# A change to a kernel

A Trainium2 kernel in Tile. Each change is traced through the code before it is run; then its result is given, and at the end why.

## The inputs

From the reference program:

~~~python
kernel_name = 'mk_decoder_preln_d1_seqx_r8_d90bc3'
~~~

The reference program's inputs, by name, type and shape:

~~~text
x: float32 [64, 64, 128]
ctx_1024: float32 [64, 64, 128]
L0_attn_W_DQ: float32 [128, 32]
L0_attn_b_DQ: float32 [32]
L0_attn_W_UQ: float32 [32, 1024]
L0_attn_b_UQ: float32 [1024]
L0_attn_W_DKV: float32 [128, 32]
L0_attn_b_DKV: float32 [32]
L0_attn_W_UK: float32 [32, 1024]
L0_attn_b_UK: float32 [1024]
L0_attn_W_UV: float32 [32, 1024]
L0_attn_b_UV: float32 [1024]
L0_attn_W_QR: float32 [32, 256]
L0_attn_b_QR: float32 [256]
L0_attn_W_KR: float32 [128, 32]
L0_attn_b_KR: float32 [32]
L0_attn_W_O: float32 [1024, 128]
L0_attn_b_O: float32 [128]
L0_xattn_Wg: float32 [128, 8]
L0_xattn_bg: float32 [8]
L0_xattn_W1: float32 [8, 128, 512]
L0_xattn_b1: float32 [8, 512]
L0_xattn_W2: float32 [8, 512, 128]
L0_xattn_b2: float32 [8, 128]
L0_ffn_gate_w: float32 [32, 128]
L0_ffn_gate_bias: float32 [32]
L0_ffn_w_gate: float32 [32, 64, 128]
L0_ffn_w_up: float32 [32, 64, 128]
L0_ffn_w_down: float32 [32, 128, 64]
L0_ffn_sh_gate: float32 [128, 128]
L0_ffn_sh_up: float32 [128, 128]
L0_ffn_sh_down: float32 [128, 128]
~~~

## The kernel

This version passes the check below.

~~~python
import math
from contextlib import ExitStack
import concourse.bass as bass
import concourse.tile as tile
from concourse import mybir
from concourse.masks import make_identity
from concourse._compat import with_exitstack
F32 = mybir.dt.float32
F32R = mybir.dt.float32r
BF16 = mybir.dt.bfloat16
I32 = mybir.dt.int32
U32 = mybir.dt.uint32
DRAM = bass.MemoryType.DRAM
AF = mybir.ActivationFunctionType
ALU = mybir.AluOpType
AX = mybir.AxisListType
PSUM = bass.MemoryType.PSUM
P = 128
D = 128
B, S = 64, 64
TOK = B * S
TB = 512
NBLK = TOK // TB
NB = TB // S
NT = TB // P
NTT = TOK // P
H = 8
NQ = H // 2
DC = 32
DK = DC + 1
KA = DC + 2 * DK
HG = 3
NG = (H + HG - 1) // HG
EX = 8
TOPK = 2
XT = 512
XC = XT // P
NX = (TOPK * TOK + EX * (XT - 1)) // XT
FC = 4
ER = 32
NCH = ER // 2
GR = 8
EPS = 1e-5
NEVER = -3.0e38
@with_exitstack
def decoder_kernel(ctx: ExitStack, tc: tile.TileContext, a: dict, out: bass.AP):
    nc = tc.nc
    wp = ctx.enter_context(tc.tile_pool(name="weights", bufs=1))
    sm = ctx.enter_context(tc.tile_pool(name="small", bufs=1))
    dram = ctx.enter_context(tc.tile_pool(name="dram", bufs=1, space=DRAM))
    def load(pool, name, shape, src=None, eng=None):
        t = pool.tile(shape, F32, tag=name, name=name)
        (eng or nc.sync).dma_start(out=t, in_=a[name] if src is None else src)
        return t
    def in_tiles(ap, blk):
        return ap[blk * TB : (blk + 1) * TB, :].rearrange("(n p) d -> p n d", p=P)
    xs = wp.tile([P, NTT, D], F32, tag="xs", name="xs")
    def xblk(blk):
        return xs[:, blk * NT : (blk + 1) * NT, :]
    nc.sync.dma_start(out=xblk(0), in_=in_tiles(a["x"], 0))
    ident = wp.tile([P, P], F32, tag="ident", name="ident")
    make_identity(nc, ident)
    neg_half = wp.tile([P, NT], F32, tag="neg_half", name="neg_half")
    nc.gpsimd.memset(neg_half, -0.5)
    def per_row(ap, shape):
        return ap.unsqueeze(ap.ndim).to_broadcast(shape)
    def pair(pool, name, shape):
        return [pool.tile(shape, F32R, tag=name + x, name=name + x) for x in "hl"]
    def split(hi, lo, src, hi_eng=None, lo_eng=None):
        if hi_eng is nc.vector:
            nc.vector.tensor_copy(hi, src)
        else:
            nc.scalar.copy(hi, src)
        (lo_eng or nc.vector).tensor_tensor(lo, src, hi, ALU.subtract)
    def mm3(out, w, x, start, stop):
        nc.tensor.matmul(out, lhsT=w[0], rhs=x[0], start=start, stop=False)
        nc.tensor.matmul(out, lhsT=w[0], rhs=x[1], start=False, stop=False)
        nc.tensor.matmul(out, lhsT=w[1], rhs=x[0], start=False, stop=stop)
    def moments(x):
        nt = x.shape[1]
        stats = sm.tile([P, NT, 6], F32, tag="stats", name="stats", bufs=2)
        mv = sm.tile([P, NT, 2], F32, tag="mv", name="mv", bufs=3)
        for n in range(nt):
            nc.vector.bn_stats(stats[:, n, :], x[:, n, :])
            nc.vector.bn_aggr(mv[:, n, :], stats[:, n, :])
        ve = sm.tile([P, NT], F32, tag="ve", name="ve", bufs=2)
        nc.vector.tensor_scalar(ve[:, 0:nt], mv[:, 0:nt, 1], EPS, None, ALU.add)
        rstd = sm.tile([P, NT], F32, tag="rstd", name="rstd", bufs=3)
        nc.gpsimd.tensor_tensor(rstd[:, 0:nt], ve[:, 0:nt], neg_half[:, 0:nt], ALU.pow)
        return mv, rstd
    def scaled(x, mv, rstd, pool, tag, bufs):
        xn = pool.tile([P, x.shape[1], D], F32, tag=tag, name=tag, bufs=bufs)
        for n in range(x.shape[1]):
            nc.vector.tensor_scalar(xn[:, n, :], x[:, n, :], mv[:, n, 0:1], rstd[:, n : n + 1], ALU.subtract, ALU.mult)
        return xn
    def scaled_act(x, mv, rstd, pool, tag, bufs):
        n = x.shape[1]
        off = sm.tile([P, NT], F32, tag="off", name="off", bufs=2)
        nc.vector.scalar_tensor_tensor(off[:, 0:n], mv[:, 0:n, 0], -1.0, rstd[:, 0:n], ALU.mult, ALU.mult)
        xn = pool.tile([P, n, D], F32, tag=tag, name=tag, bufs=bufs)
        for i in range(n):
            nc.scalar.activation(
                xn[:, i, :], x[:, i, :], AF.Identity, bias=off[:, i : i + 1], scale=rstd[:, i : i + 1]
            )
        return xn
    def transposed(src, ps, tag, cols=NT):
        pt = ps.tile([D, cols * P], F32, tag=tag, name="pt")
        for n in range(cols):
            nc.tensor.transpose(pt[:, n * P : (n + 1) * P], src[:, n, :], ident)
        return pt
    def transposed_back(yT, ps, tag, cols=NT):
        pt = ps.tile([P, cols, D], F32, tag=tag, name="pt")
        for n in range(cols):
            nc.tensor.transpose(pt[:, n, :], yT[:, n * P : (n + 1) * P], ident)
        return pt
    def drain(g):
        for _ in g:
            pass
    def together(main, n_main, side, n_side):
        done = 0
        for i, _ in enumerate(main):
            while side is not None and done < (i + 1) * n_side / n_main:
                if next(side, "end") == "end":
                    side = None
                done += 1
        if side is not None:
            drain(side)
    slots = dram.tile([NX * XT, D], F32, tag="slots", name="slots")
    results = dram.tile([NX * XT, D], F32, tag="results", name="results")
    xw = dram.tile([EX, P, 4, FC * P], F32, tag="xw", name="xw")
    slot = [wp.tile([P, NTT], U32, tag=f"slot{k}", name=f"slot{k}") for k in range(TOPK)]
    weight = [wp.tile([P, NTT], F32, tag=f"weight{k}", name=f"weight{k}") for k in range(TOPK)]
    expert = wp.tile([P, NX], I32, tag="expert", name="expert")
    tri = wp.tile([P, EX * EX], F32, tag="tri", name="tri")
    ctx_a = ExitStack()
    wa = ctx_a.enter_context(tc.tile_pool(name="attn_w", bufs=1))
    aa = ctx_a.enter_context(tc.tile_pool(name="attn_a", bufs=2))
    ps = ctx_a.enter_context(tc.tile_pool(name="ps_attn", bufs=2, space=PSUM))
    rt = ctx_a.enter_context(tc.tile_pool(name="route", bufs=1))
    ctx_p = ExitStack()
    prep = ctx_p.enter_context(tc.tile_pool(name="prep", bufs=1))
    w_in = load(wa, "w_in", [P, KA + P + 3])
    w_cq, w_z = w_in[:, 0:KA], w_in[:, KA : KA + P]
    b_cq, b_z, b_v = (w_in[:, KA + P + i : KA + P + i + 1] for i in range(3))
    w_qk = load(prep, "w_qk", [P, H * (KA + DC + 1)])
    w_uq = w_qk[:, 0 : H * KA].rearrange("p (h c) -> p h c", c=KA)
    w_uk = w_qk[:, H * KA : H * (KA + DC)].rearrange("p (h c) -> p h c", c=DC)
    b_uk = w_qk[:, H * (KA + DC) :]
    m = prep.tile([P, H, KA], F32, tag="m_f", name="m_f")
    for r in (DC, 3 * DC):
        nc.sync.dma_start(out=m[r : r + DC], in_=a["w_qr"])
    nc.sync.dma_start(out=xblk(1), in_=in_tiles(a["x"], 1))
    own = load(prep, "own", [HG * DK, HG])
    w_vo = load(prep, "w_vo", [P, H * (S + D + 1)])
    w_uv = w_vo[:, 0 : H * S].rearrange("p (h c) -> p h c", c=S)
    w_o = w_vo[:, H * S : H * (S + D)].rearrange("p (h c) -> p h c", c=D)
    b_uv = w_vo[:, H * (S + D) :]
    b_o = load(prep, "b_o", [1, D])
    m_hl = pair(wa, "m", [P, H, DK])
    ms_hl = pair(prep, "ms", [P, H, KA])
    vo = wa.tile([S + 1, NQ, D], F32, tag="vo", name="vo")
    b_k = wa.tile([HG * DK, NG], F32, tag="b_k", name="b_k")
    bs_k = prep.tile([KA, H], F32, tag="bs_k", name="bs_k")
    def groups():
        return [(g, HG * g, min(HG, H - HG * g)) for g in range(NG)]
    def prepare_keys():
        for i in range(2):
            hs = slice(i * H // 2, (i + 1) * H // 2)
            pm = ps.tile([DC, H // 2, KA], F32, tag="a", name="pm")
            for h in range(H // 2):
                g = i * H // 2 + h
                nc.tensor.matmul(pm[:, h, :], lhsT=w_uk[:, g, :], rhs=w_uq[:, g, :], start=True, stop=True)
            nc.vector.tensor_copy(m[0:DC, hs], pm)
            nc.scalar.copy(m[2 * DC : 3 * DC, hs], pm)
        split(*ms_hl, m)
        pb = ps.tile([KA, H], F32, tag="d", name="pbs")
        for h in range(H):
            nc.tensor.matmul(pb[:, h : h + 1], lhsT=w_uq[:, h, :], rhs=b_uk[:, h : h + 1], start=True, stop=True)
        nc.vector.tensor_copy(bs_k, pb)
    def prepare_more_keys():
        once = slice(DC, DC + DK)
        for t, ts in zip(m_hl, ms_hl):
            nc.gpsimd.tensor_copy(t, ts[:, :, once])
        w1q = prep.tile([P, H, DK], F32, tag="w1q", name="w1q")
        nc.gpsimd.tensor_copy(w1q, w_uq[:, :, once])
        pb = ps.tile([HG * DK, NG, HG], F32, tag="d", name="pb")
        for g, h, n in groups():
            nc.tensor.matmul(
                pb[0 : n * DK, g, 0:n], lhsT=w1q[:, h : h + n, :].rearrange("p h c -> p (h c)"),
                rhs=b_uk[:, h : h + n], start=True, stop=True,
            )
        for g, h, n in groups():
            t = prep.tile([HG * DK, HG], F32, tag="b_own", name="b_own", bufs=NG)
            nc.vector.tensor_tensor(t[0 : n * DK, 0:n], pb[0 : n * DK, g, 0:n], own[0 : n * DK, 0:n], ALU.mult)
            nc.vector.tensor_reduce(b_k[0 : n * DK, g : g + 1], t[0 : n * DK, 0:n], AX.X, ALU.add)
    def prepare_values():
        pv = ps.tile([S, NQ, D], F32, tag="a", name="pv")
        for q in range(NQ):
            for j in range(2):
                h = 2 * q + j
                nc.tensor.matmul(pv[:, q, :], lhsT=w_uv[:, h, :], rhs=w_o[:, h, :], start=j == 0, stop=j == 1)
        nc.scalar.copy(vo[0:S], pv)
        pb = ps.tile([1, D], F32, tag="d", name="pbx")
        for h in range(H):
            nc.tensor.matmul(pb, lhsT=b_uv[:, h : h + 1], rhs=w_o[:, h, :], start=h == 0, stop=False)
        for q in range(NQ):
            nc.tensor.matmul(pb, lhsT=b_v[0:S], rhs=vo[0:S, q, :], start=False, stop=q == NQ - 1)
        nc.vector.tensor_tensor(vo[S : S + 1, 0, :], pb, b_o, ALU.add)
    UB = 2
    units = [[0], [1]] + [[b, b + 1] for b in range(2, NBLK, UB)]
    cq2, zb2 = [], []
    kz2 = [wa.tile([KA, H, UB * NB, S], F32R, tag="kz0", name="kz0")]
    for k in range(2):
        cq2.append(wa.tile([KA, UB * NB, 2, S], F32R, tag=f"cq{k}", name=f"cq{k}"))
        zb2.append(wa.tile([P, UB * NB, 2, DC], F32, tag=f"zb{k}", name=f"zb{k}"))
    def blank(k, eng):
        eng.memset(cq2[k].bitcast(F32)[:, :, 1, :], 0.0)
        eng.memset(zb2[k], 0.0)
    az3 = [wa.tile([S + 1, NQ, P], F32, tag=f"az{k}", name=f"az{k}") for k in range(3)]
    def place(blk):
        return (0 if blk < 2 else blk // UB % 2), blk % UB * NB
    def keys(unit):
        n = len(unit)
        k, s0 = place(unit[0])
        cq, zb = cq2[k], zb2[k]
        xT = aa.tile([D, UB, TB], F32, tag="xT", name="xT", bufs=1)
        z = aa.tile([P, UB, TB], F32R, tag="z", name="z", bufs=1)
        for i, blk in enumerate(unit):
            x = xblk(blk)
            mv, rstd = moments(x)
            yield
            xn = scaled_act(x, mv, rstd, aa, "xn", 1)
            pt = transposed(xn, ps, "a")
            nc.scalar.copy(xT[:, i], pt)
            yield
            seqs = slice(s0 + i * NB, s0 + (i + 1) * NB)
            pq = ps.tile([KA, NB, S], F32, tag="a", name="pq")
            nc.tensor.matmul(pq.rearrange("p b t -> p (b t)"), lhsT=w_cq, rhs=xT[:, i], start=True, stop=True)
            nc.scalar.activation(cq[:, seqs, 0, :], pq, AF.Identity, bias=b_cq[0:KA])
            nc.vector.scalar_tensor_tensor(
                cq[0:DC, seqs, 0, :], pq[0:DC], b_cq[0:DC], cq[0:DC, seqs, 0, :], ALU.add, ALU.subtract
            )
            pz = ps.tile([P, TB], F32, tag="a", name="pz")
            nc.tensor.matmul(pz, lhsT=w_z, rhs=xT[:, i], start=True, stop=True)
            nc.scalar.activation(z[:, i], pz, AF.Identity, bias=b_z)
            nc.vector.scalar_tensor_tensor(z[S:P, i], pz[S:P], b_z[S:P], z[S:P, i], ALU.add, ALU.subtract)
            yield
            pv = ps.tile([P, NT, DC], F32, tag="d", name="pv")
            for t in range(NT):
                nc.tensor.matmul(
                    pv[:, t, :], lhsT=xT[:, i, t * P : (t + 1) * P], rhs=w_z[:, 0:DC], start=True, stop=True
                )
            for o in range(2):
                for j in range(2):
                    nc.scalar.copy(
                        zb[j * S : (j + 1) * S, s0 + i * NB + o : s0 + (i + 1) * NB : 2, j, :], pv[o * S : (o + 1) * S]
                    )
            yield
        if n == 1:
            kz = kz2[k]
            for h in range(H):
                pk = ps.tile([KA, NB, S], F32, tag="a", name="pks")
                o = pk.rearrange("p b t -> p (b t)")
                nc.tensor.matmul(o, lhsT=ms_hl[0][:, h, :], rhs=z[:, 0], start=True, stop=False)
                nc.tensor.matmul(o, lhsT=ms_hl[1][0:S, h, :], rhs=z[0:S, 0], start=False, stop=True)
                t = kz[:, h, s0 : s0 + NB, :]
                nc.scalar.activation(t, pk, AF.Identity, bias=bs_k[:, h : h + 1])
                r = slice(2 * DC, KA - 1)
                nc.vector.scalar_tensor_tensor(t[r], pk[r], bs_k[r, h : h + 1], t[r], ALU.add, ALU.subtract)
                if h % 2:
                    yield
            return
        kz = kz2[k]
        for g, h0, hn in groups():
            rows = hn * DK
            kk = [aa.tile([HG * DK, UB, TB], F32R, tag=f"kk{x}", name=f"kk{x}", bufs=3) for x in "hl"]
            for i in range(n):
                pk = ps.tile([HG * DK, TB], F32, tag="a", name="pk")
                w = [t[:, h0 : h0 + hn, :].rearrange("p h c -> p (h c)") for t in m_hl]
                nc.tensor.matmul(pk[0:rows], lhsT=w[0], rhs=z[:, i], start=True, stop=False)
                nc.tensor.matmul(pk[0:rows], lhsT=w[1][0:S], rhs=z[0:S, i], start=False, stop=True)
                b = b_k[0:rows, g : g + 1]
                nc.scalar.activation(kk[0][0:rows, i], pk[0:rows], AF.Identity, bias=b)
                nc.vector.scalar_tensor_tensor(
                    kk[1][0:rows, i], pk[0:rows], b, kk[0][0:rows, i], ALU.add, ALU.subtract
                )
                if i < n - 1:
                    yield
            seqs = slice(s0, s0 + n * NB)
            for j in range(hn):
                for r0, width, src in ((0, DC, kk[0]), (DC, DK, kk[0]), (DC + DK, DK, kk[1])):
                    nc.sync.dma_start(
                        out=kz[r0 : r0 + width, h0 + j, seqs, :].rearrange("c b t -> c (b t)").bitcast(F32),
                        in_=src[j * DK : j * DK + width, 0:n].rearrange("c i t -> c (i t)").bitcast(F32),
                    )
            yield
    scale = 1.0 / math.sqrt(D + DC)
    prs, ats, atTs, x_mv, xns = {}, {}, {}, {}, {}
    def scores(t):
        k, s0 = place(t // NT)
        s0 += t % NT * 2
        prs[t] = ps.tile([P, H, S], F32, tag="b", name="pr")
        for i in range(2):
            nc.tensor.matmul(
                prs[t], lhsT=cq2[k].rearrange("p b k t -> p (b k t)")[:, (2 * s0 + i) * S : (2 * s0 + i + 2) * S],
                rhs=kz2[k][:, :, s0 + i, :], start=i == 0, stop=i == 1,
            )
    def relative(t):
        shape = [P, H, S]
        pr = prs.pop(t)
        mx = sm.tile([P, H], F32, tag="amx", name="amx", bufs=2)
        nc.vector.tensor_reduce(mx, pr, AX.X, ALU.max)
        ats[t] = aa.tile(shape, F32, tag="at", name="at", bufs=4)
        nc.vector.tensor_tensor(ats[t], pr, per_row(mx, shape), ALU.subtract)
    def exponent(t):
        nc.scalar.activation(ats[t], ats[t], AF.Exp, scale=scale)
    def weighted(t):
        den = sm.tile([P, H], F32, tag="aden", name="aden", bufs=2)
        nc.vector.tensor_reduce(den, ats[t], AX.X, ALU.add)
        nc.vector.reciprocal(den, den)
        nc.gpsimd.tensor_tensor(ats[t], ats[t], per_row(den, [P, H, S]), ALU.mult)
    def turned(t):
        pt = ps.tile([P, NQ, P], F32, tag="c", name="pt_at")
        at = ats.pop(t)
        for q in range(NQ):
            nc.tensor.transpose(pt[:, q, :], at[:, 2 * q : 2 * q + 2, :].rearrange("p h t -> p (h t)"), ident)
        atTs[t] = aa.tile([P, NQ, P], F32, tag="atT", name="atT")
        nc.scalar.copy(atTs[t], pt)
    def values(t):
        k, s0 = place(t // NT)
        s0 += t % NT * 2
        pu = ps.tile([S, NQ, P], F32, tag="c", name="pu")
        atT = atTs.pop(t)
        for i in range(2):
            r = slice(i * S, (i + 1) * S)
            nc.tensor.matmul(
                pu[:, :, r], lhsT=zb2[k][:, s0 + i].rearrange("p j c -> p (j c)"), rhs=atT[:, :, r],
                start=True, stop=True,
            )
        nc.scalar.copy(az3[t % 3][0:S], pu)
    def added(t):
        az = az3[t % 3]
        po = ps.tile([P, D], F32, tag="d", name="po")
        for q in range(NQ):
            r = slice(0, S + 1 if q == 0 else S)
            nc.tensor.matmul(po, lhsT=az[r, q, :], rhs=vo[r, q, :], start=q == 0, stop=q == NQ - 1)
        nc.vector.tensor_tensor(xs[:, t, :], po, xs[:, t, :], ALU.add)
    sent = []
    def send(t):
        last = t >= NTT - NT
        xn = xns[t if last else t // NT * NT]
        for k in range(TOPK):
            i = nc.gpsimd.indirect_dma_start(
                out=slots[:, :], out_offset=bass.IndirectOffsetOnAxis(ap=slot[k][:, t : t + 1], axis=0),
                in_=xn[:, 0 if last else t % NT, :], in_offset=None,
            )
            for j in sent:
                tc.declare_no_dep(i.ins, j.ins, reason="every slot is written once")
            sent.append(i)
    def routing():
        wg = load(rt, "wg", [D, EX])
        bg = load(rt, "bg", [P, EX], a["bg"].partition_broadcast(P))
        nc.sync.dma_start(out=tri, in_=a["tri"].partition_broadcast(P))
        tri_b = rt.tile([P, P], BF16, tag="tri_b", name="tri_b")
        ones_b = rt.tile([P, P], BF16, tag="ones_b", name="ones_b")
        nc.gpsimd.memset(ones_b, 1.0)
        nc.gpsimd.memset(tri_b, 1.0)
        nc.gpsimd.affine_select(
            out=tri_b, in_=tri_b, compare_op=ALU.is_gt, fill=0.0, base=0, pattern=[[1, P]], channel_multiplier=-1
        )
        count = rt.tile([P, 32], F32, tag="count", name="count")
        nc.gpsimd.iota(count, [[1, 32]], channel_multiplier=0, allow_small_or_imprecise_dtypes=True)
        zero = rt.tile([P, D], F32, tag="zero", name="zero")
        nc.gpsimd.memset(zero, 0.0)
        shape = [P, NTT, EX]
        lg = rt.tile(shape, F32, tag="lg", name="lg")
        for blk in range(NBLK):
            cx = rt.tile([D, TB], F32, tag="ctx", name="ctx", bufs=3)
            nc.sync.dma_start(out=cx, in_=a["ctxT"][:, blk * TB : (blk + 1) * TB])
            pl = ps.tile([P, NT, EX], F32, tag="d", name="pl")
            for n in range(NT):
                nc.tensor.matmul(pl[:, n, :], lhsT=cx[:, n * P : (n + 1) * P], rhs=wg, start=True, stop=True)
            s = slice(blk * NT, (blk + 1) * NT)
            nc.vector.tensor_tensor(lg[:, s], pl, bg.unsqueeze(1).to_broadcast([P, NT, EX]), ALU.add)
            yield
        for i in range(NX):
            nc.sync.dma_start(
                out=slots[i * XT : (i + 1) * XT, :].rearrange("(p r) d -> p r d", p=P),
                in_=zero.unsqueeze(1).to_broadcast([P, XC, D]),
            )
        top = rt.tile(shape, F32, tag="top8", name="top8")
        idx = rt.tile(shape, U32, tag="idx8", name="idx8")
        for n in range(NTT):
            nc.vector.max(top[:, n, :], lg[:, n, :])
            nc.vector.max_index(idx[:, n, :], top[:, n, :], lg[:, n, :])
            if n % 8 == 7:
                yield
        ex = rt.tile([P, NTT], F32, tag="ex", name="ex")
        nc.vector.tensor_tensor(ex, top[:, :, 1], top[:, :, 0], ALU.subtract)
        nc.scalar.activation(ex, ex, AF.Exp)
        nc.vector.tensor_scalar(weight[0], ex, 1.0, None, ALU.add)
        nc.vector.reciprocal(weight[0], weight[0])
        nc.vector.tensor_tensor(weight[1], ex, weight[0], ALU.mult)
        best = rt.tile([P, TOPK, NTT], F32, tag="best2", name="best2")
        one = [rt.tile(shape, F32, tag=f"one{k}", name=f"one{k}") for k in range(TOPK)]
        numbers = count[:, 0:EX].unsqueeze(1).to_broadcast(shape)
        for k in range(TOPK):
            nc.vector.tensor_copy(best[:, k, :], idx[:, :, k])
            nc.vector.tensor_tensor(one[k], numbers, per_row(best[:, k, :], shape), ALU.is_equal)
        mask = rt.tile(shape, BF16, tag="mask", name="mask")
        nc.vector.tensor_tensor(mask, one[0], one[1], ALU.add)
        yield
        pp = ps.tile(shape, F32, tag="d", name="pp")
        nc.tensor.matmul(
            pp.rearrange("p n e -> p (n e)"), lhsT=tri_b, rhs=mask.rearrange("p n e -> p (n e)"),
            start=True, stop=False,
        )
        for s in range(1, NTT):
            nc.tensor.matmul(
                pp[:, s:].rearrange("p n e -> p (n e)"), lhsT=ones_b,
                rhs=mask[:, 0 : NTT - s].rearrange("p n e -> p (n e)"), start=False, stop=s == NTT - 1,
            )
        mine = rt.tile([P, EX], F32, tag="mine", name="mine")
        nc.vector.tensor_reduce(mine, mask.rearrange("p n e -> p e n"), AX.X, ALU.add)
        mine_b = rt.tile([P, EX], BF16, tag="mine_b", name="mine_b")
        nc.vector.tensor_copy(mine_b, mine)
        pn = ps.tile([P, EX], F32, tag="d", name="pn")
        nc.tensor.matmul(pn, lhsT=ones_b, rhs=mine_b, start=True, stop=True)
        yield
        square = [P, EX, EX]
        full = rt.tile([P, EX], F32, tag="full", name="full")
        nc.vector.tensor_scalar(full, count[:, 0:EX], float(XT), None, ALU.mult)
        t8 = rt.tile(square, F32, tag="t8", name="t8")
        tiles = rt.tile([P, EX], F32, tag="tiles", name="tiles")
        nc.vector.tensor_copy(tiles, pn)
        nc.vector.tensor_tensor(t8, per_row(tiles, square), full.unsqueeze(1).to_broadcast(square), ALU.is_gt)
        nc.vector.tensor_reduce(tiles, t8, AX.X, ALU.add)
        base = rt.tile([P, EX], F32, tag="base", name="base")
        nc.vector.tensor_tensor(
            t8, tri.rearrange("p (e j) -> p e j", j=EX), tiles.unsqueeze(1).to_broadcast(square), ALU.mult
        )
        nc.vector.tensor_reduce(base, t8, AX.X, ALU.add)
        nc.vector.tensor_tensor(tiles, tiles, base, ALU.add)
        past = rt.tile([P, NX, EX], F32, tag="past", name="past")
        nc.vector.tensor_tensor(
            past, per_row(count[:, 0:NX], [P, NX, EX]), tiles.unsqueeze(1).to_broadcast([P, NX, EX]), ALU.is_ge
        )
        ef = rt.tile([P, NX], F32, tag="ef", name="ef")
        nc.vector.tensor_reduce(ef, past, AX.X, ALU.add)
        nc.vector.tensor_scalar(expert, ef, float(EX - 1), None, ALU.min)
        nc.vector.tensor_scalar(base, base, float(XT), None, ALU.mult)
        pos = rt.tile(shape, F32, tag="pos", name="pos")
        nc.vector.tensor_tensor(pos, pp, base.unsqueeze(1).to_broadcast(shape), ALU.add)
        yield
        for k in range(TOPK):
            nc.vector.tensor_tensor(one[k], one[k], pos, ALU.mult)
            nc.vector.tensor_reduce(best[:, k, :], one[k], AX.X, ALU.add)
            nc.vector.tensor_copy(slot[k], best[:, k, :])
        yield
    def expert_weights():
        for e in range(EX):
            for k in range(2):
                st = stg.tile([P, FC * P], F32, tag="st", name="st", bufs=2)
                if k == 0:
                    nc.sync.dma_start(out=st, in_=a["w1"][e])
                else:
                    nc.sync.dma_start(
                        out=st.rearrange("p (c d) -> p c d", d=D), in_=a["w2"][e].rearrange("(c p) d -> p c d", p=P)
                    )
                w = stg.tile([P, 2, FC * P], F32R, tag="wsp", name="wsp", bufs=2)
                split(w[:, 0], w[:, 1], st)
                nc.sync.dma_start(out=xw[e, :, 2 * k : 2 * k + 2, :], in_=w.bitcast(F32))
                yield
    idle = prep.tile([P, TB], BF16, tag="idle", name="idle")
    nc.vector.memset(idle, 0.0)
    warm = ps.tile([P, TB], F32, tag="b", name="warm")
    for i in range(12):
        nc.tensor.matmul(warm, lhsT=idle[:, 0:P], rhs=idle, start=True, stop=True)
    blank(0, nc.vector)
    first = keys(units[0])
    for i in range(2):
        next(first)
    prepare_keys()
    drain(first)
    blank(1, nc.gpsimd)
    for k in range(3):
        nc.gpsimd.memset(az3[k][S : S + 1, 0, :], 1.0)
    scores(0)
    route = routing()
    next(route)
    prepare_values()
    nc.sync.dma_start(
        out=xs[:, 2 * NT :, :], in_=a["x"][2 * TB :, :].rearrange("(n p) d -> p n d", p=P)
    )
    experts = expert_weights()
    todo = []
    routed = False
    side, unit = None, 1
    lag = 6
    nkeys = {1: 4 + H // 2, UB: (4 + NG) * UB}
    for t in range(NTT + lag):
        blk = t // NT
        if t == NT:
            prepare_more_keys()
            ctx_p.close()
            stg = ctx_a.enter_context(tc.tile_pool(name="staged", bufs=1))
            kz2.append(stg.tile([KA, H, UB * NB, S], F32R, tag="kz1", name="kz1"))
        if side is None and unit < len(units) and t >= units[unit - 1][0] * NT + (2 if unit > 2 else 0):
            side = keys(units[unit])
            left = NT * len(units[unit - 1])
            per = nkeys[len(units[unit])] / (left * (0.8 if unit == 1 else 0.4))
            done = want = 0
            unit += 1
        def some(part):
            nonlocal side, done, want
            if side is None:
                return
            want += per * part
            while done < want and side is not None:
                done += 1
                if next(side, "end") == "end":
                    side = None
        if 0 <= t - 1 < NTT:
            weighted(t - 1)
        if t < NTT:
            relative(t)
        if 0 <= t - 2 < NTT:
            turned(t - 2)
        some(0.34)
        if t < NTT:
            exponent(t)
        if 0 <= t - 3 < NTT:
            values(t - 3)
        some(0.33)
        if 0 <= t - 4 < NTT:
            added(t - 4)
            b, i = (t - 4) // NT, (t - 4) % NT
            if b == NBLK - 1:
                x = xs[:, t - 4 : t - 3, :]
                x_mv[t - 4] = moments(x)
            elif i == NT - 1:
                x_mv[b * NT] = moments(xblk(b))
        if t - 5 in x_mv or (t - 5) - NT + 1 in x_mv:
            i = min(x_mv)
            n = 1 if i >= NTT - NT else NT
            xns[i] = scaled(xs[:, i : i + n, :], *x_mv.pop(i), aa, "xo", 5)
            todo += range(i, i + n)
        if t + 1 < NTT:
            if t % NT == NT - 1 and side is not None and units[unit - 1][0] <= blk + 1:
                drain(side)
                side = None
            scores(t + 1)
        some(0.33)
        if not routed:
            routed = next(route, "end") == "end"
            if t < NT:
                routed = routed or next(route, "end") == "end"
                routed = routed or next(route, "end") == "end"
        else:
            if t > NT:
                next(experts, None)
            for _ in range(2 if len(todo) > 2 * NT else 1):
                if todo:
                    send(todo.pop(0))
    drain(experts)
    for t in todo:
        send(t)
    ctx_a.close()
    wf = ctx.enter_context(tc.tile_pool(name="ffn_w", bufs=1))
    f_gate, f_up = (pair(wf, n, [D, NCH + 1, P]) for n in ("f_gate", "f_up"))
    f_down = pair(wf, "f_down", [P, NCH + 1, D])
    gate_w = pair(wf, "gate_w", [D, ER])
    gate_b = load(wf, "gate_b", [P, ER], a["gate_b"].partition_broadcast(P))
    ctx_x = ExitStack()
    xa = ctx_x.enter_context(tc.tile_pool(name="expert_a", bufs=2))
    ps = ctx_x.enter_context(tc.tile_pool(name="ps_expert", bufs=2, space=PSUM))
    def ffn_weights():
        def one(pr, at, src):
            st = xa.tile([P, 512], F32, tag="st", name="st")
            if src.ndim == 2:
                v = st[:, 0 : src.shape[-1]]
            else:
                v = st[:, 0 : src.shape[-1] * src.shape[-2]].rearrange("p (c d) -> p c d", d=src.shape[-1])
            nc.sync.dma_start(out=v, in_=src)
            split(at(pr[0]), at(pr[1]), v)
        one(gate_w, lambda t: t, a["gate_w"])
        yield
        for k in [NCH, *range(0, NCH, 4)]:
            s = slice(k, k + (1 if k == NCH else 4))
            for pr, n in ((f_gate, "f_gate"), (f_up, "f_up"), (f_down, "f_down")):
                one(pr, lambda t: t[:, s, :], a[n][:, s, :])
                yield
    def fetch(i):
        e = nc.sync.value_load(expert[0:1, i : i + 1], min_val=0, max_val=EX - 1)
        w = xa.tile([P, 4, FC * P], F32R, tag="w", name="w", bufs=3)
        nc.sync.dma_start(out=w.bitcast(F32), in_=xw[bass.ds(e, 1)].rearrange("o p k f -> (o p) k f"))
        b = xa.tile([P, FC + 1], F32, tag="b", name="b", bufs=3)
        nc.sync.dma_start(out=b, in_=a["b12"][bass.ds(e, 1)].rearrange("o p k -> (o p) k"))
        x = xa.tile([P, XC, D], F32, tag="x", name="x", bufs=3)
        nc.sync.dma_start(out=x, in_=slots[i * XT : (i + 1) * XT, :].rearrange("(p c) d -> p c d", c=XC))
        return w, b, x
    def expert_tiles():
        fetched = {i: fetch(i) for i in range(2)}
        xTs = {}
        def turn(i):
            pt = transposed(fetched[i][2], ps, "t", XC)
            xTs[i] = [xa.tile([D, XT], F32R, tag=f"xT{k}", name=f"xT{k}") for k in "hl"]
            split(*xTs[i], pt)
        turn(0)
        hs, pys = {}, {}
        def finish(i):
            yT = xa.tile([D, XT], F32, tag="yT", name="yT")
            nc.scalar.activation(yT, pys.pop(i), AF.Identity, bias=fetched[i][1][:, FC : FC + 1])
            return yT
        def store(i, yT):
            pt = transposed_back(yT, ps, "t", XC)
            y = xa.tile([P, XC, D], F32, tag="y", name="y")
            nc.scalar.copy(y, pt)
            nc.sync.dma_start(out=results[i * XT : (i + 1) * XT, :].rearrange("(p c) d -> p c d", c=XC), in_=y)
        def up(i, f):
            w, b, _ = fetched[i]
            ph = ps.tile([P, XT], F32, tag="ph", name="ph", bufs=3)
            s = slice(f * P, (f + 1) * P)
            mm3(ph, (w[:, 0, s], w[:, 1, s]), xTs[i], True, True)
            h = xa.tile([P, XT], F32, tag="h", name="h", bufs=3)
            nc.scalar.activation(h, ph, AF.Relu, bias=b[:, f : f + 1])
            hs[i, f] = [xa.tile([P, XT], F32R, tag=f"h{k}", name=f"h{k}", bufs=4) for k in "hl"]
            split(*hs[i, f], h, hi_eng=nc.vector if f % 2 else None)
        def down(i, f):
            if f == 0:
                pys[i] = ps.tile([D, XT], F32, tag="py", name="py")
            w = fetched[i][0]
            s = slice(f * P, (f + 1) * P)
            mm3(pys[i], (w[:, 2, s], w[:, 3, s]), hs.pop((i, f)), f == 0, f == FC - 1)
        steps = [(i, f) for i in range(NX) for f in range(FC)]
        lag = 2
        y = {}
        for k in range(len(steps) + lag + 3):
            if k < len(steps):
                i, f = steps[k]
                if f == 0 and i + 2 < NX:
                    fetched[i + 2] = fetch(i + 2)
                up(i, f)
                if f == 1 and i + 1 < NX:
                    turn(i + 1)
            if 0 <= k - lag < len(steps):
                i, f = steps[k - lag]
                down(i, f)
                if f == FC - 1:
                    y[i] = finish(i)
            if k - lag - 2 >= 0 and (k - lag - 2) % FC == FC - 1 and (k - lag - 2) // FC < NX:
                i = (k - lag - 2) // FC
                store(i, y.pop(i))
                fetched.pop(i)
            yield
    together(expert_tiles(), NX * FC, ffn_weights(), 18)
    ctx_x.close()
    fa = ctx.enter_context(tc.tile_pool(name="ffn_a", bufs=2))
    ps = ctx.enter_context(tc.tile_pool(name="ps_ffn", bufs=1, space=PSUM))
    gathered = {}
    def gather(blk):
        g = [fa.tile([P, NT, D], F32, tag=f"g{k}", name=f"g{k}") for k in range(TOPK)]
        gathered[blk] = g
        for n in range(NT):
            t = blk * NT + n
            for k in range(TOPK):
                nc.gpsimd.indirect_dma_start(
                    out=g[k][:, n, :], out_offset=None, in_=results[:, :],
                    in_offset=bass.IndirectOffsetOnAxis(ap=slot[k][:, t : t + 1], axis=0),
                )
            yield
    def routed_weights(xT):
        pl = ps.tile([P, NT, ER], F32, tag="t", name="pl")
        for n in range(NT):
            mm3(pl[:, n, :], [t[:, n * P : (n + 1) * P] for t in xT], gate_w, True, True)
        shape = [P, NT, ER]
        groups = [P, NT * GR, 4]
        scores = sm.tile(shape, F32, tag="scores", name="scores")
        nc.scalar.activation(scores, pl, AF.Sigmoid)
        yield
        sc = sm.tile(shape, F32, tag="sc", name="sc")
        nc.vector.tensor_tensor(sc, scores, gate_b.unsqueeze(1).to_broadcast(shape), ALU.add)
        g4 = sc.rearrange("p n (g k) -> p (n g) k", k=4)
        pairs = sm.tile([P, NT * GR, 6], F32, tag="pairs", name="pairs")
        nc.vector.tensor_tensor(pairs[:, :, 0:3], g4[:, :, 0:3], g4[:, :, 1:4], ALU.add)
        nc.vector.tensor_tensor(pairs[:, :, 3:5], g4[:, :, 0:2], g4[:, :, 2:4], ALU.add)
        nc.vector.tensor_tensor(pairs[:, :, 5:6], g4[:, :, 0:1], g4[:, :, 3:4], ALU.add)
        best = sm.tile([P, NT, GR], F32, tag="best", name="best")
        nc.vector.tensor_reduce(best.rearrange("p n g -> p (n g)"), pairs, AX.X, ALU.max)
        yield
        chosen = sm.tile([P, NT, GR], F32, tag="chosen", name="chosen")
        top4 = sm.tile([P, NT, GR], F32, tag="top4", name="top4")
        for n in range(NT):
            nc.vector.max(top4[:, n, :], best[:, n, :])
        nc.vector.memset(top4[:, :, 4:GR], NEVER)
        for n in range(NT):
            nc.vector.match_replace(chosen[:, n, :], top4[:, n, :], best[:, n, :], NEVER)
        nc.vector.tensor_tensor(chosen, chosen, best, ALU.not_equal)
        masked = sm.tile(shape, F32, tag="masked", name="masked")
        nc.vector.tensor_tensor(
            masked.rearrange("p n (g k) -> p (n g) k", k=4), g4,
            per_row(chosen.rearrange("p n g -> p (n g)"), groups), ALU.mult,
        )
        nc.vector.tensor_scalar(masked, masked, 0.0, None, ALU.add)
        yield
        left = sm.tile(shape, F32, tag="left", name="left")
        for n in range(NT):
            top = sm.tile([P, 8], F32, tag="top", name="top", bufs=4)
            nc.vector.max(top, masked[:, n, :])
            nc.vector.match_replace(left[:, n, :], top, masked[:, n, :], NEVER)
        c = sm.tile(shape, F32, tag="c32", name="c32")
        nc.vector.tensor_tensor(c, left, masked, ALU.not_equal)
        nc.vector.tensor_tensor(c, c, scores, ALU.mult)
        den = sm.tile([P, NT], F32, tag="den", name="den")
        nc.vector.tensor_reduce(den, c, AX.X, ALU.add)
        nc.vector.tensor_scalar(den, den, 1e-20, 0.4, ALU.add, ALU.mult)
        nc.vector.reciprocal(den, den)
        nc.vector.tensor_tensor(c, c, per_row(den, shape), ALU.mult)
        yield
        pt = ps.tile([ER, TB], F32, tag="t", name="pt")
        for n in range(NT):
            nc.tensor.transpose(pt[:, n * P : (n + 1) * P], c[:, n, :], ident)
        cT = fa.tile([ER, TB], F32, tag="c32T", name="c32T")
        nc.scalar.copy(cT, pt)
        d = dram.tile([ER, TB], F32, tag="c32d", name="c32d", bufs=2)
        nc.sync.dma_start(out=d, in_=cT)
        yield d
    ready = {}
    def begin(blk):
        x = xblk(blk)
        g = gathered.pop(blk)
        xT = [fa.tile([D, TB], F32R, tag=f"xT{k}", name=f"xT{k}") for k in "hl"]
        ready[blk] = [xT, None]
        pt = ps.tile([D, TB], F32, tag="t", name="pt")
        for n in range(NT):
            t = blk * NT + n
            for k in range(TOPK):
                nc.vector.scalar_tensor_tensor(
                    x[:, n, :], g[k][:, n, :], weight[k][:, t : t + 1], x[:, n, :], ALU.mult, ALU.add
                )
            mv, rstd = moments(x[:, n : n + 1, :])
            xn = scaled_act(x[:, n : n + 1, :], mv, rstd, fa, "xn", 4)
            s = slice(n * P, (n + 1) * P)
            nc.tensor.transpose(pt[:, s], xn[:, 0, :], ident)
            split(xT[0][:, s], xT[1][:, s], pt[:, s])
            if n % 2:
                yield
        for d in routed_weights(xT):
            ready[blk][1] = d
            yield
    def routed_experts(blk):
        x = xblk(blk)
        acc = ps.tile([D, TB], F32, tag="acc", name="acc")
        order = [NCH, *range(NCH)]
        hs, cs = {}, [None]
        xT, cd = ready[blk]
        def up(k):
            if k < NCH:
                if k % 2 == 0:
                    cs[0] = fa.tile([P, 2, TB], F32, tag="c", name="c")
                    rows = cd.rearrange("(k j) t -> j k t", j=2)
                    for j in range(2):
                        nc.sync.dma_start(
                            out=cs[0][j * 64 : (j + 1) * 64], in_=rows[j, k : k + 2, :].partition_broadcast(64)
                        )
                c = cs[0][:, k % 2, :]
            pg = ps.tile([P, TB], F32, tag="ps", name="pg", bufs=5)
            mm3(pg, (f_gate[0][:, k, :], f_gate[1][:, k, :]), xT, True, True)
            pu = ps.tile([P, TB], F32, tag="ps", name="pu", bufs=5)
            mm3(pu, (f_up[0][:, k, :], f_up[1][:, k, :]), xT, True, True)
            g = fa.tile([P, TB], F32, tag="g", name="g", bufs=3)
            nc.scalar.activation(g, pg, AF.Silu)
            gu = fa.tile([P, TB], F32, tag="gu", name="gu", bufs=6)
            nc.vector.tensor_tensor(gu, g, pu, ALU.mult)
            if k < NCH:
                nc.gpsimd.tensor_tensor(gu, gu, c, ALU.mult)
            hs[k] = [fa.tile([P, TB], F32R, tag=f"h{i}", name=f"h{i}", bufs=3) for i in "hl"]
            split(*hs[k], gu)
        def down(k):
            mm3(acc, (f_down[0][:, k, :], f_down[1][:, k, :]), hs.pop(k), k == order[0], k == order[-1])
        lag = 2
        for j in range(len(order) + lag):
            if j < len(order):
                up(order[j])
            if j >= lag:
                down(order[j - lag])
            yield
        yT = fa.tile([D, TB], F32, tag="yT", name="yT", bufs=1)
        nc.scalar.copy(yT, acc)
        yield
        pt = transposed_back(yT, ps, "t2")
        nc.vector.tensor_tensor(x, pt, x, ALU.add)
        nc.sync.dma_start(out=in_tiles(out, blk), in_=x)
        yield
    def next_block(blk):
        yield from begin(blk)
        if blk + 1 < NBLK:
            yield from gather(blk + 1)
    ctx.enter_context(tc.manual_schedule(engines={mybir.EngineType.Pool}))
    drain(gather(0))
    drain(begin(0))
    drain(gather(1))
    for blk in range(NBLK):
        together(routed_experts(blk), 18, next_block(blk + 1) if blk + 1 < NBLK else None, 24)
def laid_out(i):
    import numpy as np
    g = {k: np.asarray(v) for k, v in i.items()}
    f = np.float32
    def c(v):
        return np.ascontiguousarray(v)
    at, xa, ff = "L0_attn_", "L0_xattn_", "L0_ffn_"
    stack = [*range(DC), *range(DK), *range(DK)]
    def heads(w, b, width):
        return np.concatenate([w, b[None]], 0).reshape(DK, H, width).transpose(2, 1, 0)[:, :, stack]
    def flat(v):
        return v.reshape(P, -1)
    def column(v):
        return np.concatenate([v, np.zeros(P - len(v), f)])[:, None]
    def per_head(w):
        return w.reshape(DC, H, D).transpose(2, 1, 0)
    w_uv = np.zeros((D, NQ, 2, 2, DC), f)
    for j in range(2):
        w_uv[:, :, j, j, :] = per_head(g[at + "W_UV"])[:, j::2, :]
    z_w = np.concatenate([g[at + "W_DKV"], g[at + "W_KR"]], 1)
    z_b = np.concatenate([g[at + "b_DKV"], g[at + "b_KR"]])
    b_dq, one = g[at + "b_DQ"], np.ones(1, f)
    def columns(routed, shared):
        m = np.concatenate([routed.reshape(ER * 64, D), shared], 0)
        return c(m.reshape(NCH + 1, P, D).transpose(2, 0, 1))
    down = np.concatenate(
        [g[ff + "w_down"].transpose(0, 2, 1).reshape(ER * 64, D), g[ff + "sh_down"].T], 0
    )
    return {
        "x": g["x"].reshape(TOK, D),
        "ctxT": c(g["ctx_1024"].reshape(TOK, D).T),
        "w_in": c(np.concatenate([
            g[at + "W_DQ"], g[at + "W_DQ"], np.zeros((D, 1), f), g[at + "W_DQ"], np.zeros((D, 1), f), z_w, z_w,
            column(np.concatenate([b_dq, b_dq, one, b_dq, one])), column(np.concatenate([z_b, z_b])),
            column(np.concatenate([g[at + "b_DKV"]] * 2)),
        ], 1)),
        "w_qk": c(np.concatenate([
            flat(heads(g[at + "W_UQ"], g[at + "b_UQ"], D)), flat(per_head(g[at + "W_UK"])), g[at + "b_UK"].reshape(H, D).T
        ], 1)),
        "w_qr": c(heads(g[at + "W_QR"], g[at + "b_QR"], DC)),
        "own": c(np.repeat(np.eye(HG, dtype=f), DK, 0)),
        "w_vo": c(np.concatenate([
            flat(w_uv), flat(g[at + "W_O"].reshape(H, D, D).transpose(1, 0, 2)), g[at + "b_UV"].reshape(H, D).T
        ], 1)),
        "b_o": g[at + "b_O"][None],
        "wg": g[xa + "Wg"],
        "bg": g[xa + "bg"],
        "tri": c(np.tril(np.ones((8, 8), f), -1).reshape(-1)),
        "b12": c(np.concatenate([g[xa + "b1"].reshape(EX, FC, P), g[xa + "b2"][:, None]], 1).transpose(0, 2, 1)),
        "w1": g[xa + "W1"],
        "w2": g[xa + "W2"],
        "gate_w": c(g[ff + "gate_w"].T),
        "gate_b": g[ff + "gate_bias"],
        "f_gate": columns(g[ff + "w_gate"], g[ff + "sh_gate"]),
        "f_up": columns(g[ff + "w_up"], g[ff + "sh_up"]),
        "f_down": c(down.reshape(NCH + 1, P, D).transpose(1, 0, 2)),
    }
def kernel(**inputs):
    import concourse.bacc as bacc
    from concourse.bass_utils import run_bass_kernel_spmd
    nc = bacc.Bacc("TRN2", target_bir_lowering=False, num_devices=1)
    arrays, aps = {}, {}
    for name, v in laid_out(inputs).items():
        arrays[f"in_{name}"] = v
        aps[name] = nc.dram_tensor(f"in_{name}", v.shape, mybir.dt.from_np(v.dtype), kind="ExternalInput").ap()
    out = nc.dram_tensor("out_x", (TOK, D), F32, kind="ExternalOutput").ap()
    with tile.TileContext(nc, schedule_with_timeline_sim=True) as tc:
        decoder_kernel(tc, aps, out)
    r = run_bass_kernel_spmd(nc, [arrays], core_ids=[0])
    return r.results[0]["out_x"].reshape(B, S, D)
~~~

## The check

Each version is built for the chip and then run in the instruction-level simulator with its race detector on. The run must end, and the outputs must be finite and agree with the reference within bounds. A version can fail by a data race, a semaphore race, a deadlock, NaN or inf, wrong values, a read of memory that it has not written, or a refusal by the build. The simulator fills memory that was never written with NaN and refuses most reads of bytes that still belong to an earlier tile. Tile gives a tile its slot at its first write; tiles of one tag take their slots in the order in which the code first writes them, while other ready work may be reordered; a deadlock over slots is found when the kernel is built.

## Change 1, to the kernel above

~~~diff
--- before.py
+++ after.py
@@ -658,17 +658,14 @@
     fa = ctx.enter_context(tc.tile_pool(name="ffn_a", bufs=2))
     ps = ctx.enter_context(tc.tile_pool(name="ps_ffn", bufs=1, space=PSUM))
     gathered = {}
-    def gather(blk):
-        g = [fa.tile([P, NT, D], F32, tag=f"g{k}", name=f"g{k}") for k in range(TOPK)]
-        gathered[blk] = g
-        for n in range(NT):
-            t = blk * NT + n
-            for k in range(TOPK):
-                nc.gpsimd.indirect_dma_start(
-                    out=g[k][:, n, :], out_offset=None, in_=results[:, :],
-                    in_offset=bass.IndirectOffsetOnAxis(ap=slot[k][:, t : t + 1], axis=0),
-                )
-            yield
+    def gather(blk, n, k):
+        if n == 0 and k == 0:
+            gathered[blk] = [fa.tile([P, NT, D], F32, tag=f"g{k}", name=f"g{k}") for k in range(TOPK)]
+        t = blk * NT + n
+        nc.gpsimd.indirect_dma_start(
+            out=gathered[blk][k][:, n, :], out_offset=None, in_=results[:, :],
+            in_offset=bass.IndirectOffsetOnAxis(ap=slot[k][:, t : t + 1], axis=0),
+        )
     def routed_weights(xT):
         pl = ps.tile([P, NT, ER], F32, tag="t", name="pl")
         for n in range(NT):
@@ -725,83 +722,143 @@
         d = dram.tile([ER, TB], F32, tag="c32d", name="c32d", bufs=2)
         nc.sync.dma_start(out=d, in_=cT)
         yield d
-    ready = {}
-    def begin(blk):
+    order = [NCH, *range(NCH)]
+    CH = len(order)
+    xTs, pts, cds, cs, pgu, gus, hs, accs, lns = {}, {}, {}, {}, {}, {}, {}, {}, {}
+    def summed(blk, n):
+        t = blk * NT + n
+        x = xs[:, t, :]
+        for k in range(TOPK):
+            nc.vector.scalar_tensor_tensor(
+                x, gathered[blk][k][:, n, :], weight[k][:, t : t + 1], x, ALU.mult, ALU.add
+            )
+        lns[t] = moments(xs[:, t : t + 1, :])
+    def normalised(blk, n):
+        t = blk * NT + n
+        lns[t] = scaled_act(xs[:, t : t + 1, :], *lns.pop(t), fa, "xn", 3)
+    def turned(blk, n):
+        if n == 0:
+            xTs[blk] = [fa.tile([D, TB], F32R, tag=f"xT{k}", name=f"xT{k}") for k in "hl"]
+            pts[blk] = ps.tile([D, TB], F32, tag="t", name="pt")
+        s = slice(n * P, (n + 1) * P)
+        nc.tensor.transpose(pts[blk][:, s], lns.pop(blk * NT + n)[:, 0, :], ident)
+        nc.scalar.copy(xTs[blk][0][:, s], pts[blk][:, s])
+    def rest(blk, n):
+        s = slice(n * P, (n + 1) * P)
+        nc.vector.tensor_tensor(xTs[blk][1][:, s], pts[blk][:, s], xTs[blk][0][:, s], ALU.subtract)
+    def start(blk):
+        for n in range(NT + 3):
+            for i, part in enumerate((summed, normalised, turned, rest)):
+                if 0 <= n - i < NT:
+                    part(blk, n - i)
+            yield
+        for cds[blk] in routed_weights(xTs[blk]):
+            yield
+    def up(q):
+        blk, k = q // CH, order[q % CH]
+        pgu[q] = [ps.tile([P, TB], F32, tag="ps", name=n, bufs=5) for n in ("pg", "pu")]
+        for p, w in zip(pgu[q], (f_gate, f_up)):
+            mm3(p, (w[0][:, k, :], w[1][:, k, :]), xTs[blk], True, True)
+    def gate(q):
+        gus[q] = fa.tile([P, TB], F32, tag="g", name="g", bufs=GB)
+        nc.scalar.activation(gus[q], pgu[q][0], AF.Silu)
+    def gated(q):
+        nc.vector.tensor_tensor(gus[q], gus[q], pgu.pop(q)[1], ALU.mult)
+    def combine(blk, i):
+        cs[blk, i] = fa.tile([P, 2, TB], F32, tag="c", name="c", bufs=3)
+        rows = cds[blk].rearrange("(k j) t -> j k t", j=2)
+        for j in range(2):
+            nc.sync.dma_start(
+                out=cs[blk, i][j * 64 : (j + 1) * 64], in_=rows[j, 2 * i : 2 * i + 2, :].partition_broadcast(64)
+            )
+    def weighted(q):
+        blk, k = q // CH, order[q % CH]
+        if k < NCH:
+            nc.gpsimd.tensor_tensor(gus[q], gus[q], cs[blk, k // 2][:, k % 2, :], ALU.mult)
+    def high(q):
+        hs[q] = [fa.tile([P, TB], F32R, tag=f"h{i}", name=f"h{i}", bufs=7) for i in "hl"]
+        nc.scalar.copy(hs[q][0], gus[q])
+    def low(q):
+        nc.vector.tensor_tensor(hs[q][1], gus.pop(q), hs[q][0], ALU.subtract)
+    def down(q):
+        blk, k = q // CH, order[q % CH]
+        if q % CH == 0:
+            accs[blk] = ps.tile([D, TB], F32, tag="acc", name="acc")
+        mm3(accs[blk], (f_down[0][:, k, :], f_down[1][:, k, :]), hs.pop(q), q % CH == 0, q % CH == CH - 1)
+    def end(blk):
+        yT = fa.tile([D, TB], F32, tag="yT", name="yT", bufs=1)
+        nc.scalar.copy(yT, accs.pop(blk))
+        yield
         x = xblk(blk)
-        g = gathered.pop(blk)
-        xT = [fa.tile([D, TB], F32R, tag=f"xT{k}", name=f"xT{k}") for k in "hl"]
-        ready[blk] = [xT, None]
-        pt = ps.tile([D, TB], F32, tag="t", name="pt")
-        for n in range(NT):
-            t = blk * NT + n
-            for k in range(TOPK):
-                nc.vector.scalar_tensor_tensor(
-                    x[:, n, :], g[k][:, n, :], weight[k][:, t : t + 1], x[:, n, :], ALU.mult, ALU.add
-                )
-            mv, rstd = moments(x[:, n : n + 1, :])
-            xn = scaled_act(x[:, n : n + 1, :], mv, rstd, fa, "xn", 4)
-            s = slice(n * P, (n + 1) * P)
-            nc.tensor.transpose(pt[:, s], xn[:, 0, :], ident)
-            split(xT[0][:, s], xT[1][:, s], pt[:, s])
-            if n % 2:
-                yield
-        for d in routed_weights(xT):
-            ready[blk][1] = d
-            yield
-    def routed_experts(blk):
-        x = xblk(blk)
-        acc = ps.tile([D, TB], F32, tag="acc", name="acc")
-        order = [NCH, *range(NCH)]
-        hs, cs = {}, [None]
-        xT, cd = ready[blk]
-        def up(k):
-            if k < NCH:
-                if k % 2 == 0:
-                    cs[0] = fa.tile([P, 2, TB], F32, tag="c", name="c")
-                    rows = cd.rearrange("(k j) t -> j k t", j=2)
-                    for j in range(2):
-                        nc.sync.dma_start(
-                            out=cs[0][j * 64 : (j + 1) * 64], in_=rows[j, k : k + 2, :].partition_broadcast(64)
-                        )
-                c = cs[0][:, k % 2, :]
-            pg = ps.tile([P, TB], F32, tag="ps", name="pg", bufs=5)
-            mm3(pg, (f_gate[0][:, k, :], f_gate[1][:, k, :]), xT, True, True)
-            pu = ps.tile([P, TB], F32, tag="ps", name="pu", bufs=5)
-            mm3(pu, (f_up[0][:, k, :], f_up[1][:, k, :]), xT, True, True)
-            g = fa.tile([P, TB], F32, tag="g", name="g", bufs=3)
-            nc.scalar.activation(g, pg, AF.Silu)
-            gu = fa.tile([P, TB], F32, tag="gu", name="gu", bufs=6)
-            nc.vector.tensor_tensor(gu, g, pu, ALU.mult)
-            if k < NCH:
-                nc.gpsimd.tensor_tensor(gu, gu, c, ALU.mult)
-            hs[k] = [fa.tile([P, TB], F32R, tag=f"h{i}", name=f"h{i}", bufs=3) for i in "hl"]
-            split(*hs[k], gu)
-        def down(k):
-            mm3(acc, (f_down[0][:, k, :], f_down[1][:, k, :]), hs.pop(k), k == order[0], k == order[-1])
-        lag = 2
-        for j in range(len(order) + lag):
-            if j < len(order):
-                up(order[j])
-            if j >= lag:
-                down(order[j - lag])
-            yield
-        yT = fa.tile([D, TB], F32, tag="yT", name="yT", bufs=1)
-        nc.scalar.copy(yT, acc)
-        yield
         pt = transposed_back(yT, ps, "t2")
         nc.vector.tensor_tensor(x, pt, x, ALU.add)
         nc.sync.dma_start(out=in_tiles(out, blk), in_=x)
         yield
-    def next_block(blk):
-        yield from begin(blk)
-        if blk + 1 < NBLK:
-            yield from gather(blk + 1)
-    ctx.enter_context(tc.manual_schedule(engines={mybir.EngineType.Pool}))
-    drain(gather(0))
-    drain(begin(0))
-    drain(gather(1))
-    for blk in range(NBLK):
-        together(routed_experts(blk), 18, next_block(blk + 1) if blk + 1 < NBLK else None, 24)
+    HOLD, RATE, START1, GB = 9, 0.5, 3, 11
+    def weigh_at(q):
+        if 0 < q < CH:
+            return max(q + 1, HOLD + int((q - 1) * RATE))
+        return q + 1
+    ctx.enter_context(tc.manual_schedule(engines={
+        mybir.EngineType.PE, mybir.EngineType.DVE, mybir.EngineType.Activation, mybir.EngineType.Pool
+    }))
+    for n in range(3):
+        for k in range(TOPK):
+            gather(0, n, k)
+    first = start(0)
+    next(first)
+    for k in range(TOPK):
+        gather(0, 3, k)
+    for n in range(NT + 2):
+        next(first)
+    for n in range(NT):
+        for k in range(TOPK):
+            gather(1, n, k)
+    NQC = NBLK * CH
+    at = {}
+    for q in range(NQC):
+        w = weigh_at(q)
+        for i, part in enumerate((weighted, high, low, down)):
+            at.setdefault(w + i, {}).setdefault(part, []).append(q)
+        if order[q % CH] < NCH and order[q % CH] % 2 == 0:
+            c = w - 5 if q >= CH else max(w - 5, HOLD - 1)
+            if q >= 7:
+                c = max(c, weigh_at(q - 5))
+            at.setdefault(c, {}).setdefault(combine, []).append(q)
+    starts, ends = [first], []
+    for s in range(NQC + 6):
+        now = at.get(s, {})
+        for b in range(1, NBLK):
+            if s == (START1 if b == 1 else (b - 1) * CH):
+                starts.append(start(b))
+        for q in now.get(high, ()):
+            high(q)
+        if s < NQC:
+            up(s)
+            gate(s)
+        if 0 <= s - 1 < NQC:
+            gated(s - 1)
+        for q in now.get(weighted, ()):
+            weighted(q)
+        b, i = s // CH + 2, s % CH - 4
+        if b < NBLK and 0 <= i < NT * TOPK:
+            gather(b, i // TOPK, i % TOPK)
+        for q in now.get(low, ()):
+            low(q)
+        for q in now.get(down, ()):
+            down(q)
+            if q % CH == CH - 1:
+                ends.append(end(q // CH))
+        for g in list(starts):
+            if next(g, "end") == "end":
+                starts.remove(g)
+        for g in list(ends):
+            if next(g, "end") == "end":
+                ends.remove(g)
+        for q in now.get(combine, ()):
+            combine(q // CH, order[q % CH] // 2)
+    for g in ends:
+        drain(g)
 def laid_out(i):
     import numpy as np
     g = {k: np.asarray(v) for k, v in i.items()}
~~~

### Trace

**1. The hunks.**
- `gather(blk, n, k)`: one indirect DMA per call. It touches tags `g0`/`g1` (2 slots each), `results` and `slot[k]`.
- `begin` becomes `summed`, `normalised`, `turned`, `rest` and `start`. They touch `xs`, `mv`/`rstd`, `xn` (4→3), `xTh`/`xTl` (2) and PSUM `t` (1).
- `routed_experts` becomes `up`, `gate`, `gated`, `combine`, `weighted`, `high`, `low`, `down` and `end`. `gu` is gone, `g` goes 3→11, `h` 3→7, `c` 2→3. PSUM uses are `ps` (5), `acc` (1) and `t2` (1).
- `manual_schedule` now covers PE, DVE, Activation and Pool.
- The driver is a table `at` from step to parts, run for `s` in 0..141.

**2. Space.** In bytes per partition, `fa` holds:
- `g0`/`g1` 8192, `xn` 1536, `xT` 8192, `c32T` 4096
- `c` 12288, `g` 22528, `h` 28672, `yT` 2048

That sums to 87552. `ffn_w` holds 52608, `weights` about 17800 and `small` about 4600. The total is about 162600, against the about 208 KiB that the Trainium skill calls usable. PSUM is 5+1+1+1 = 8 banks, the whole of it. Both fit.

**3. Names.** `turned` and `weighted` are rebound in the same function scope. Does the attention loop call the new ones? That loop finishes before the new `def` lines execute, so it sees the old bindings. `up`, `down`, `hs` and `xTs` inside `expert_tiles` are its own locals. `for cds[blk] in routed_weights(...)` is a legal target. It stores None four times, then `d`.

**4. Gathers.** Slices n=0..2 of block 0 are issued, then `next(first)` runs `summed(0, 0)`, which reads slice 0. Slice 3 is issued next and read by `summed(0, 3)` three iterations later, so it is written first. Block 1 is gathered before the loop and summed at s=3..6. In the loop, `b, i = s // CH + 2, s % CH - 4` gives block 2 at s=4..11 and block 3 at s=21..28.
- The slot of block 2 needs block 0's sums, which are all issued before the loop.
- Block 3 needs block 1's sums, issued by s=6.
- Block 2 is summed from s=17. Block 7 is gathered at 89..96 and summed from 102.

Two slots suffice, and each slice precedes its read.

**5. The `start` pipeline.** It makes seven yields, then five from `routed_weights`. `first` gets 1+6 nexts, so its routed parts fall at s=0..4 and `cds[0]` holds `d` at s=4. `start(1)` begins at s=3, and its first `turned` is at s=5. PSUM `t` has one slot. Can `pts[1]` meet block 0's last use? The transposes into `pt` and the `cT` copy are issued at s=4, before s=5. For block 1, `rest` ends at s=9, `pl` is at 10 and `pt` at 14. `pts[2]` comes at 17+2=19. Each tile is finished in program order before the next.

**6. `xn`, `mv` and `xT`.** In one iteration, `normalised(n-1)` precedes `turned(n-2)`, so two `xn` are live against 3. Two `mv`/`rstd` pairs are live against 3. `xTs[2]` is first written at s=19. `xTs[0]` is last read by `up(16)` at s=16, so 2 slots hold. `up(17)` reads `xTs[1]`, complete at s=9. `up(34)` reads `xTs[2]`, complete at 23.

**7. `pts` bank sharing.** `rest(n-1)` reads columns after `turned(n)` has transposed into the same bank. The Trainium skill's PSUM page says a first-flag write clears bits over the bank but not data, so those columns stay. Nothing accumulates there. Tile serialises different engines on one bank, so no collision follows.

**8. `weigh_at`.** q=0 → 1. For q=1..16 it gives 9,9,10,10,11,11,12,12,13,13,14,14,15,15,16,17. From q=17 it is q+1, so it is monotone. `gated(q)` is issued at q+1, ahead of `weighted` in the same step, so w ≥ q+1 is safe for q=135 at s=136 too.

**9. Tag `g`, 11 slots.** `gate(s)` is issued before `low` in a step, so reuse by q+11 is safe if w(q)+2 ≤ q+10. q=1 gives 11 ≤ 11, exactly met. At s=11, tiles 1..10 are live and tile 11 takes the slot of 0. At s=12, the tiles of q=1 and q=2 were released at s=11. The rest have more slack. The tightest count closes without a cycle.

**10. Tag `h`, 7 slots.** `high` is at w+1 and comes before `down` (w+3) in a step. At s=12, q=1..4 are held and q=5,6 arrive, making 6. At s=13, q=3..8 make 6. In steady state there are 3. `hl` is written a step later, so it needs fewer. `down` at w+3 follows `low` at w+2.

**11. Tag `c`, 3 slots.** q=1,3,5 are all combined at s=8 and fill the slots. q=7 has c = max(8, `weigh_at(2)`=9) = 9. There `weighted(2)`, the last reader of the first tile, is issued earlier in step 9, since `combine` is last. q=9 is at 10 and q=15 at 13, before its use at 16. Block boundary: q=18 is at max(14, 15) = 15, and the third tile back is q=11/12, done at 14. q=20 is at 16, and that tile ends with q=14 at 15. From then on, q-4 against `weigh_at(q-5)` = q-4, with `weighted` first.

Is `cds[blk]` still None at any combine? Block 0 needs it at 8 and has it at 4. Block 1 needs it at 15 and has it at 3+11=14. Block 2 needs it at 35-4=31 and has it at 28. It is never None. Block 2 writes its `c32d` at 28, after block 0's last combine at 13.

**12. PSUM `ps` and `acc`.** `up(s)` makes tiles 2s and 2s+1. With 5 slots they need tiles 2s-5 (`pu` of s-3) and 2s-4 (`pg` of s-2), both read already. `down(16)` is at s=20 and appends `end(0)`, whose `scalar.copy(yT, ...)` is issued in that step. `down(17)` opens `accs[1]` at s=21. One bank suffices. Each group starts at q%17==0 and stops at 16.

**13. In-order engines.** Four engines now keep program order. A cycle would need an instruction to wait on something written later. Steps 4 to 12 place the last accesses and the producers of the slots they count earlier. SP stays free, and its DMAs wait only on earlier work. How the manual order joins the preceding unordered phase is not printed, but the gathers on Pool already follow it.

**14. Tail and operands.** `down(135)` is at 139, and `end(7)` steps at 139 and 140. The range reaches 141, so the last output DMA is issued. `gated` takes one PSUM and one SBUF input in place. The Pool multiply touches only SBUF. `high` and `rest` write the same dtypes that `split` wrote. The arithmetic per element is unchanged.

**15. Weighing.** The riskiest new accesses are `gate(12)` on an 11-slot tag, under fixed engine order, and the `combine` of q=7 on 3 slots. The first closes by `low(1)` at s=11, the second by `c = max(c, weigh_at(q - 5))` with `combine` last in the step. No fault is found. What remains is the manual ordering of four engines against the earlier phase. The forecast is a pass.

Verdict before the run: it passes the check (chance of passing: 87 in 100).

### Result

The version passed the check.

## Why change 1 passed

A near version deadlocked:

~~~text
DeadlockException: Deadlock detected!
Tile acc_5425 (needed by I-5426, InstMatmult from kernel.py::76) is waiting for a slot of tag 'acc' (without tag= or offset=, a tile's tag is its name) of pool 'ps_ffn' (bufs=1); all of that tag's slots are held by acc_4832.
Tile c_5470 (needed by I-5471, InstDMACopy from kernel.py::771) is waiting for a slot of tag 'c' (without tag= or offset=, a tile's tag is its name) of pool 'ffn_a' (bufs=3); all of that tag's slots are held by c_5241, c_5314, c_5398.
If the tiles on a line above must be live at the same time, raise bufs= for their tag or give some of them another tag.
[cut]
~~~

From that version to this one:

~~~diff
--- before.py
+++ after.py
@@ -777,5 +777,5 @@
             nc.gpsimd.tensor_tensor(gus[q], gus[q], cs[blk, k // 2][:, k % 2, :], ALU.mult)
     def high(q):
-        hs[q] = [fa.tile([P, TB], F32R, tag=f"h{i}", name=f"h{i}", bufs=4) for i in "hl"]
+        hs[q] = [fa.tile([P, TB], F32R, tag=f"h{i}", name=f"h{i}", bufs=7) for i in "hl"]
         nc.scalar.copy(hs[q][0], gus[q])
     def low(q):
@@ -795,5 +795,5 @@
         nc.sync.dma_start(out=in_tiles(out, blk), in_=x)
         yield
-    HOLD, RATE, START1, GB = 9, 0.6, 3, 10
+    HOLD, RATE, START1, GB = 9, 0.5, 3, 11
     def weigh_at(q):
         if 0 < q < CH:
@@ -822,5 +822,8 @@
             at.setdefault(w + i, {}).setdefault(part, []).append(q)
         if order[q % CH] < NCH and order[q % CH] % 2 == 0:
-            at.setdefault(w - 5 if q >= CH else max(w - 5, HOLD - 1), {}).setdefault(combine, []).append(q)
+            c = w - 5 if q >= CH else max(w - 5, HOLD - 1)
+            if q >= 7:
+                c = max(c, weigh_at(q - 5))
+            at.setdefault(c, {}).setdefault(combine, []).append(q)
     starts, ends = [first], []
     for s in range(NQC + 6):
~~~

The most fragile place is the single `acc` bank where blocks meet. Here `weigh_at(16)` is 17, so `down(16)` runs at s=20. `end(0)` then issues `nc.scalar.copy(yT, accs.pop(blk))` in that step. `down(17)`, the next `acc` tile's first write, comes at s=21.

With `RATE` 0.6, `weigh_at(16)` is 9+int(9.0) = 18 and `weigh_at(17)` is also 18, so both `down` calls fall at s=21. PE order puts `down(17)` ahead of the transpose of `turned(2, 2)`. Activation order puts that part's `nc.scalar.copy` ahead of the `yT` copy, because `starts` is stepped before `ends`. `down(17)` waits for the `yT` copy, which sits behind a copy that waits for a transpose behind `down(17)`: a cycle.

The message prints acc_5425, needed by a matmul, blocked by acc_4832. Matching them to blocks 1 and 0 is likely, from the schedule. The c_5470 line is likely downstream: `rest(2, 1)` shares the transposed bank, stalls DVE before `gated(21)`, and so stalls `weighted(21)`.

The deciding rule comes from the code plus the message: under fixed engine order, a slot's last reader must not queue behind work that follows the slot's next writer. `RATE` 0.5 keeps it. The `h`, `GB` and `combine` edits alone were not run.

On a chip. No chip run of this version is shown, and a pass in the simulator leaves that open.

The trace in hindsight. The forecast was right. Step 12 decided it: `down(16)` at s=20 with its copy, `down(17)` at s=21. Recounted: `weigh_at`, the 87552 bytes, the `g`, `h` and `c` counts, and the generator steps. Step 12 did not follow the `yT` copy behind `turned` on Activation, the path that closes the near version's cycle, and step 9's "tightest count" drew the attention instead. Step 13 stated the absence of a cycle generally, from the earlier steps. It also left open how the manual order joins the earlier phase, which is not printed; the pass settles that for the build and simulator.

To carry over. When several engines are put in fixed program order over a one-slot PSUM tag, compute the step of the old tile's last reader and of the new tile's first writer at each block boundary, then list what stands between them on both engines' queues.
